# A change to a kernel

A Trainium2 kernel in raw Bass. Each change is traced through the code before it is run; then its result is given, and at the end why.

## The inputs

From the reference program:

~~~python
kernel_name = 'mk_perceiver_d1_seqx_r2_171e0f'
~~~

The reference program's inputs, by name, type and shape:

~~~text
x: float32 [16, 64, 512]
ctx_1024: float32 [16, 1601, 512]
L0_xattn_Wq: float32 [512, 512]
L0_xattn_Wk: float32 [512, 512]
L0_xattn_Wv: float32 [512, 512]
L0_xattn_Wp: float32 [512, 512]
L0_xattn_bp: float32 [512]
L0_attn_Wq: float32 [512, 512]
L0_attn_bq: float32 [512]
L0_attn_Wk: float32 [512, 512]
L0_attn_bk: float32 [512]
L0_attn_Wv: float32 [512, 512]
L0_attn_bv: float32 [512]
L0_attn_Wo: float32 [512, 512]
L0_attn_bo: float32 [512]
L0_ffn_W_fc: float32 [2048, 512]
L0_ffn_W_proj: float32 [512, 2048]
~~~

## The kernel

This version passes the check below. Parts that the changes do not touch are left out, as marked.

~~~python
import numpy as np
import concourse.bass as bass
from concourse import mybir
from contextlib import ExitStack
F32 = mybir.dt.float32
F32R = mybir.dt.float32r
ALU = mybir.AluOpType
ACT = mybir.ActivationFunctionType
AX = mybir.AxisListType
B, N, M, D = 16, 64, 1601, 512
H, DH = 16, 32
FF = 2048
P = 128
DC = D // P
MP = M + M % 2
TOK = B * N
TT = TOK // P
JT = -(-M // P)
JL = M - (JT - 1) * P
KW = 402
KC = -(-MP // KW)
KWL = MP - (KC - 1) * KW
NBLK = H * DH // P
PAIRS = H // 2
TG = -(-JT // 2)
RING = 3
PT_RING = 4
# ... lines 28 to 57 stand in the diff
assert NU % RING == 0
PV_CREDIT, EXP_CREDIT, O_CREDIT, S_CREDIT, ST_CREDIT = 8, 2, 1, 1, 16
PV_N = NBLK * TG
def kchunk(c):
    return c * KW, KW if c < KC - 1 else KWL
def jtile(t):
    return P if t < JT - 1 else JL
def prologue(nc, x, wq, wk, wv, q_dram, wk_s, wv_s, ident):
    ctx = ExitStack()
    with ctx:
        sb = lambda n, s, d=F32: ctx.enter_context(nc.sbuf_tensor(n, s, d))
        sem = lambda n: ctx.enter_context(nc.semaphore(n))
        xs = sb("p_x", [P, TT, D])
        xn = sb("p_xn", [P, TT, D])
        xnT = sb("p_xnT", [P, DC, TOK])
        wq_sb = sb("p_wq", [P, DC, D])
        wraw = sb("p_wraw", [P, 2, DC, D])
        qs = sb("p_q", [P, NBLK, 2, TOK], F32R)
        stats = sb("p_stats", [P, TT, 6])
        mv = sb("p_mv", [P, TT, 2])
        ve = sb("p_ve", [P, 5, TT])
        ps = [ctx.enter_context(nc.psum_tensor(f"p_ps{i}", [P, 512], F32)) for i in range(4)]
        x_in, wq_in, w_in = sem("p_x_in"), sem("p_wq_in"), sem("p_w_in")
        ident_ok, ln_step, root_ok, xn_ok = sem("p_ident"), sem("p_ln_step"), sem("p_root"), sem("p_xn")
        xt_ps, xt_ok, q_ps, q_hi, q_lo, q_out = (sem("p_xt_ps"), sem("p_xt_ok"), sem("p_q_ps"),
                                                 sem("p_q_hi"), sem("p_q_lo"), sem("p_q_out"))
        w_hi, w_lo = sem("p_w_hi"), sem("p_w_lo")
        block = ctx.enter_context(nc.Block())
        @block.sync
        def _(sp):
            sp.dma_start(xs[:], x.rearrange("(t p) d -> p t d", p=P)).then_inc(x_in, 16)
            sp.dma_start(wq_sb[:], wq.rearrange("(c p) e -> p c e", p=P)).then_inc(wq_in, 16)
            sp.dma_start(wraw[:, 0], wk.rearrange("(c p) e -> p c e", p=P)).then_inc(w_in, 16)
            sp.dma_start(wraw[:, 1], wv.rearrange("(c p) e -> p c e", p=P)).then_inc(w_in, 16)
            sp.wait_ge(q_lo, NBLK * 2)
# ... lines 93 to 95 left out
        def _(pool):
            pool.memset(ident[:], 0.0).then_inc(ident_ok, 1)
            pool.wait_ge(ident_ok, 1)
            pool.affine_select(out=ident[:], in_=ident[:], compare_op=ALU.not_equal, fill=1.0, base=0,
                               pattern=[[-1, P]], channel_multiplier=1).then_inc(ident_ok, 1)
        @block.vector
        def _(dve):
# ... lines 103 to 113 left out
            dve.reciprocal(ve[:, 2, :], ve[:, 1, :]).then_inc(ln_step, 1)
            dve.wait_ge(ln_step, step + 2)
            dve.tensor_tensor(ve[:, 3, :], ve[:, 2, :], ve[:, 2, :], ALU.mult).then_inc(ln_step, 1)
            dve.wait_ge(ln_step, step + 3)
            dve.tensor_tensor(ve[:, 4, :], ve[:, 3, :], ve[:, 0, :], ALU.mult).then_inc(ln_step, 1)
            dve.wait_ge(ln_step, step + 4)
            dve.tensor_scalar(ve[:, 3, :], ve[:, 4, :], -0.5, 1.5, ALU.mult, ALU.add).then_inc(ln_step, 1)
            dve.wait_ge(ln_step, step + 5)
            dve.tensor_tensor(ve[:, 4, :], ve[:, 2, :], ve[:, 3, :], ALU.mult).then_inc(ln_step, 1)
            dve.wait_ge(ln_step, step + 6)
            for t in range(TT):
                dve.tensor_scalar(xn[:, t, :], xs[:, t, :], mv[:, t, 0:1], ve[:, 4, t:t + 1],
                                  ALU.subtract, ALU.mult).then_inc(xn_ok, 1)
            for w, dst in enumerate((wk_s, wv_s)):
                dve.wait_ge(w_hi, w + 1)
                dve.tensor_tensor(dst[:, 1], wraw[:, w], dst[:, 0].bitcast(F32), ALU.subtract).then_inc(w_lo, 1)
            for n in range(NBLK * 2):
# ... lines 131 to 136 left out
        def _(act):
            act.wait_ge(ln_step, 2 * TT + 1)
            act.activation(ve[:, 1, :], ve[:, 0, :], ACT.Sqrt).then_inc(root_ok, 1)
            for w, dst in enumerate((wk_s, wv_s)):
                act.wait_ge(w_in, 32)
                act.activation(dst[:, 0], wraw[:, w], ACT.Copy).then_inc(w_hi, 1)
            for t in range(TT):
                act.wait_ge(xt_ps, t + 1)
                act.activation(xnT[:, :, t * P:(t + 1) * P],
                               ps[t % 4][:].rearrange("p (c q) -> p c q", c=DC), ACT.Copy).then_inc(xt_ok, 1)
            for n in range(NBLK * 2):
                i, half = n // 2, n % 2
                act.wait_ge(q_ps, n + 1)
                act.activation(qs[:, i, 0, half * 512:half * 512 + 512], ps[n % 4][:], ACT.Copy).then_inc(q_hi, 1)
        @block.tensor
        def _(pe):
            pe.wait_ge(ident_ok, 2)
            for t in range(TT):
# ... lines 155 to 157 left out
                for c in range(DC):
                    mm = pe.transpose(ps[t % 4][:, c * P:(c + 1) * P], xn[:, t, c * P:(c + 1) * P], ident[:])
                mm.then_inc(xt_ps, 1)
            pe.wait_ge(wq_in, 16)
            pe.wait_ge(xt_ok, TT)
            for n in range(NBLK * 2):
                i, half = n // 2, n % 2
                if n >= 4:
                    pe.wait_ge(q_lo, n - 3)
                for c in range(DC):
                    mm = pe.matmul(ps[n % 4][:], wq_sb[:, c, i * P:(i + 1) * P],
                                   xnT[:, c, half * 512:half * 512 + 512], start=(c == 0), stop=(c == DC - 1))
                mm.then_inc(q_ps, 1)
def cross_attention(nc, yT, q_dram, o_dram, wk_s, wv_s, ident):
    ctx = ExitStack()
    with ctx:
        sb = lambda n, s, d=F32: ctx.enter_context(nc.sbuf_tensor(n, s, d))
        sem = lambda n: ctx.enter_context(nc.semaphore(n))
        y_raw = sb("y_raw", [P, 2, MP])
        y_hi = sb("y_hi", [P, DC, MP], F32R)
        y_lo = sb("y_lo", [P, DC, MP], F32R)
        k_s = sb("k_s", [P, 2, 2, MP], F32R)
        v_sb = sb("v_sb", [P, JT, D])
        q_s = sb("q_s", [P, 2, NBLK * 2, P], F32R)
        prob = sb("prob", [P, P_RING, MP])
        pT = sb("pT", [P, PT_RING, 512])
        o_sb = sb("o_sb", [P, NBLK, N])
        peak = sb("peak", [P, 2, 4])
        total = sb("total", [P, 2, 4])
        s_ps = ctx.enter_context(nc.psum_tensor("s_ps", [P, KC * 512], F32))
        ring = [ctx.enter_context(nc.psum_tensor(f"ring{i}", [P, 512], F32)) for i in range(RING)]
        o_ps = ctx.enter_context(nc.psum_tensor("o_ps", [P, N], F32))
# ... lines 190 to 195 stand in the diff
        peak_step = sem("peak_step")
        bias_ok, exp_ok, norm_ok = sem("bias_ok"), sem("exp_ok"), sem("norm_ok")
# ... lines 198 to 211 stand in the diff
        def bank(u):
            return ring[(FIRST + u) % RING]
        @block.sync
        def _(sp):
            sp.sem_inc(o_stored, ST_CREDIT)
            def load(batch, c):
                sp.dma_start(y_raw[:, c % 2, :],
                             yT[bass.ds(batch, 1), c].rearrange("a p m -> (a p) m")).then_inc(y_in[c % 2], 16)
            def load_q(batch):
                for k in range(4):
                    for second in range(2):
                        g = 2 * second + k % 2
                        sp.dma_start(
                            q_s[k * DH:(k + 1) * DH, second, :, (k % 2) * N:(k % 2 + 1) * N].bitcast(F32),
                            q_dram[g * DH:(g + 1) * DH, :, bass.ds(batch * N, N)]).then_inc(q_in, 16)
            for c in range(DC):
                if c >= 2:
                    sp.wait_ge(y_lo_ok, c - 1)
                load(0, c)
            sp.wait_ge(q_zero, 1)
            load_q(0)
            def store(batch):
                sp.wait_ge(o_out, O_CREDIT + NBLK * (batch + 1))
                sp.dma_start(o_dram[:, :, bass.ds(batch * N, N)], o_sb[:]).then_inc(o_stored, 16)
            with sp.Fori(0, B - 1) as b:
                for c in range(DC):
                    sp.wait_ge(y_lo_ok, DC * (b + 1) + c - 1)
                    load(b + 1, c)
                sp.wait_ge(s_full, S_CREDIT + 2 * PAIRS * (b + 1))
                load_q(b + 1)
                store(b)
            store(B - 1)
# ... lines 244 to 272 stand in the diff
                                m = jtile(t)
# ... lines 274 to 288 stand in the diff
                        act.wait_ge(bias_ok, pair + 1)
                        dst = prob[:, p % P_RING, :]
                        act.activation(dst[:, 0:3 * KW].rearrange("p (c k) -> p c k", c=3),
                                       s_v[:, 0:3, 0:KW], ACT.Exp, bias=peak[:, p % 2, 2:3], scale=SCALE,
                                       accum_out=total[:, p % 2, 0:1]).then_inc(exp_ok, 1)
# ... lines 294 to 323 stand in the diff
        @block.vector
        def _(dve):
            def split(batch, c):
                dve.wait_ge(y_hi_ok, DC * batch + c + 1)
                dve.tensor_tensor(y_lo[:, c, :], y_raw[:, c % 2, :], y_hi[:, c, :].bitcast(F32),
                                  ALU.subtract).then_inc(y_lo_ok, 1)
            def empty_k(src, act_count, i, c):
                at, w = kchunk(c)
                dve.wait_ge(act_out, act_count)
                k0, k1 = k_s[:, i % 2, 0, at:at + w], k_s[:, i % 2, 1, at:at + w]
                dve.tensor_tensor(k0[64:P], src[0:64, 0:w], k0[0:64].bitcast(F32), ALU.subtract)
                dve.tensor_tensor(k1[0:64], src[64:P, 0:w], k1[64:P].bitcast(F32),
                                  ALU.subtract).then_inc(dve_out, 1)
            def run(batch, order, units):
                u = 0
# ... lines 339 to 345 stand in the diff
                                m = jtile(t)
# ... lines 347 to 360 stand in the diff
                        dve.tensor_reduce(peak[:, p % 2, 1:2], s_v[:, 3, 0:M - 3 * KW], AX.X,
                                          ALU.max).then_inc(peak_step, 1)
                        dve.wait_ge(peak_step, small + 2)
                        dve.tensor_scalar(peak[:, p % 2, 2:3], peak[:, p % 2, 0:1], peak[:, p % 2, 1:2],
# ... lines 365 to 385 stand in the diff
                                dve.tensor_copy(pT[0:m, (TG * i + g) % PT_RING, 0:w],
                                                bank(u)[0:m, 0:w]).then_inc(dve_out, 1)
                            u += 1
            for c in range(DC):
                split(0, c)
            for c in range(KC):
                empty_k(ring[c % RING], c + 1, 0, c)
            with dve.Fori(0, B - 1) as b:
                run(b, STEADY, UNITS)
            run(B - 1, LAST, LAST_UNITS)
        @block.tensor
        def _(pe):
            def three(out, left, right, rows, cols):
                for c in range(DC):
                    for n, (a, b) in enumerate(((0, 0), (1, 0), (0, 1))):
                        mm = pe.matmul(out, left(a, c), right(b, c),
                                       start=(c == 0 and n == 0), stop=(c == DC - 1 and n == 2))
                return mm
            y_part = (y_hi, y_lo)
            def project_k(out, i, c):
                at, w = kchunk(c)
                return three(out[:, 0:w], lambda a, d: wk_s[:, a, d, i * P:(i + 1) * P],
                             lambda a, d: y_part[a][:, d, at:at + w], P, w)
            def project_v(out, t):
                m = jtile(t)
                return three(out[0:m, :], lambda a, d: y_part[a][:, d, t * P:t * P + m],
                             lambda a, d: wv_s[:, a, d, :], m, D)
            def scores(batch, p):
                pair = PAIRS * batch + p
                for c in range(KC):
                    at, w = kchunk(c)
                    if c == 0:
                        pe.wait_ge(exp_ok, EXP_CREDIT + 2 * pair - 1)
                    if c == KC - 1:
                        pe.wait_ge(exp_ok, EXP_CREDIT + 2 * pair)
                    for part in range(2):
                        mm = pe.matmul(s_v[:, c, 0:w], q_s[:, p % 2, p // 2 * 2 + part, :],
                                       k_s[:, (p // 2) % 2, p % 2, at:at + w], start=(part == 0), stop=(part == 1))
                    if c >= KC - 2:
                        mm.then_inc(s_full, 1)
            def run(batch, order, units):
                u = 0
                number = {(x[0], x[1]): n for n, x in enumerate(units)}
                for step in order:
                    if step[0] == "V":
                        pe.wait_ge(y_lo_ok, DC * (batch + 1))
                        for t in range(JT):
                            emptied(pe, batch, units, u - RING)
# ... lines 434 to 487 stand in the diff
            for c in range(KC):
                if c >= RING:
                    pe.wait_ge(dve_out, c - RING + 1)
                project_k(ring[c % RING], 0, c).then_inc(full, 1)
            pe.wait_ge(dve_out, KC)
            with pe.Fori(0, B - 1) as b:
                run(b, STEADY, UNITS)
            run(B - 1, LAST, LAST_UNITS)
def three_passes(pe, out, left, right):
    for c in range(DC):
        for n, (a, b) in enumerate(((0, 0), (1, 0), (0, 1))):
            mm = pe.matmul(out, left(a, c), right(b, c),
                           start=(c == 0 and n == 0), stop=(c == DC - 1 and n == 2))
    return mm
def project_and_norm(nc, tag, left, w, x, xnT, rows, ident, load=None, split_hi=None, split_lo=None,
                     ready=None, bias=None):
    ctx = ExitStack()
    with ctx:
        sb = lambda n, s, d=F32: ctx.enter_context(nc.sbuf_tensor(f"{tag}_{n}", s, d))
        sem = lambda n: ctx.enter_context(nc.semaphore(f"{tag}_{n}"))
        stats, mv = sb("stats", [P, TT, 6]), sb("mv", [P, TT, 2])
        ve = sb("ve", [P, 5, TT])
        bank = [ctx.enter_context(nc.psum_tensor(f"{tag}_ps{i}", [P, 512], F32)) for i in range(8)]
        biased, added, step, var_ok, root_ok = sem("biased"), sem("added"), sem("step"), sem("var"), sem("root")
        xn_ok, full, turned, hi_ok, lo_ok = sem("xn_ok"), sem("full"), sem("turned"), sem("hi_ok"), sem("lo_ok")
        block = ctx.enter_context(nc.Block())
        xn = rows.rearrange("p (t d) -> p t d", t=TT)
        HALF = TT // 2
        @block.sync
        def _(sp):
# ... lines 518 to 520 left out
        def _(pool):
            bias(pool, biased)
        @block.vector
        def _(dve):
# ... lines 525 to 527 left out
            for half in range(2):
                tiles = range(half * HALF, (half + 1) * HALF)
                for t in tiles:
                    dve.wait_ge(biased, t + 1)
                    dve.wait_ge(full, t + 1)
                    dve.tensor_tensor(x[:, t, :], bank[t % 4][:], x[:, t, :], ALU.add).then_inc(added, 1)
# ... lines 534 to 537 left out
                first = n - HALF
                for k, t in enumerate(tiles):
                    dve.wait_ge(step, first + k + 1)
                    dve.bn_aggr(mv[:, t, :], stats[:, t, :]).then_inc(step, 1)
                    n += 1
                at = slice(half * HALF, (half + 1) * HALF)
                dve.wait_ge(step, n)
                dve.tensor_scalar_add(ve[:, 0, at], mv[:, at, 1], EPS).then_inc(var_ok, 1)
                dve.wait_ge(root_ok, half + 1)
                dve.reciprocal(ve[:, 2, at], ve[:, 1, at]).then_inc(step, 1)
                n += 1
                for out, a, b in ((3, 2, 2), (4, 3, 0)):
                    dve.wait_ge(step, n)
                    dve.tensor_tensor(ve[:, out, at], ve[:, a, at], ve[:, b, at], ALU.mult).then_inc(step, 1)
                    n += 1
                dve.wait_ge(step, n)
                dve.tensor_scalar(ve[:, 3, at], ve[:, 4, at], -0.5, 1.5, ALU.mult, ALU.add).then_inc(step, 1)
                n += 1
                dve.wait_ge(step, n)
                dve.tensor_tensor(ve[:, 4, at], ve[:, 2, at], ve[:, 3, at], ALU.mult).then_inc(step, 1)
                n += 1
                dve.wait_ge(step, n)
                for t in tiles:
                    dve.tensor_scalar(xn[:, t, :], x[:, t, :], mv[:, t, 0:1], ve[:, 4, t:t + 1],
                                      ALU.subtract, ALU.mult).then_inc(xn_ok, 1)
            for t in range(TT):
                dve.wait_ge(hi_ok, t + 1)
                dve.tensor_tensor(xnT[:, 1, :, t * P:(t + 1) * P],
                                  bank[4 + t % 4][:].rearrange("p (c q) -> p c q", c=DC),
                                  xnT[:, 0, :, t * P:(t + 1) * P].bitcast(F32), ALU.subtract).then_inc(lo_ok, 1)
        @block.scalar
        def _(act):
            if split_hi:
                split_hi(act)
            for half in range(2):
                at = slice(half * HALF, (half + 1) * HALF)
                act.wait_ge(var_ok, half + 1)
                act.activation(ve[:, 1, at], ve[:, 0, at], ACT.Sqrt).then_inc(root_ok, 1)
            for t in range(TT):
                act.wait_ge(turned, t + 1)
                act.activation(xnT[:, 0, :, t * P:(t + 1) * P],
                               bank[4 + t % 4][:].rearrange("p (c q) -> p c q", c=DC),
                               ACT.Copy).then_inc(hi_ok, 1)
        @block.tensor
        def _(pe):
            if ready:
                ready(pe)
            for t in range(TT):
                if t >= 4:
                    pe.wait_ge(added, t - 3)
                three_passes(pe, bank[t % 4][:], lambda a, c: left[:, a, c, t * P:(t + 1) * P],
                             lambda a, c: w[:, a, c, :]).then_inc(full, 1)
            for t in range(TT):
# ... lines 591 to 593 left out
                for c in range(DC):
                    mm = pe.transpose(bank[4 + t % 4][:, c * P:(c + 1) * P], xn[:, t, c * P:(c + 1) * P], ident[:])
                mm.then_inc(turned, 1)
def cross_output(nc, x, o_dram, wp, bp, att, x_sb, xnT, w_raw, w_in, attn_w, ident):
    ctx = ExitStack()
    with ctx:
        rows = ctx.enter_context(nc.sbuf_tensor("co_rows", [P, TT * D], F32))
# ... lines 601 to 603 left out
        sem = lambda n: ctx.enter_context(nc.semaphore(n))
        wp_in, o_in, x_in, bp_in = sem("wp_in"), sem("o_in"), sem("x_in"), sem("bp_in")
        split_up, split_low = sem("co_split_hi"), sem("co_split_lo")
        o_raw = rows[:].rearrange("p (c t) -> p c t", c=DC)
        def load(sp):
# ... lines 609 to 612 left out
            for n, w in enumerate(attn_w):
                sp.dma_start(w_raw[:, n], w.rearrange("(c p) e -> p c e", p=P)).then_inc(w_in[n], 16)
        def split_hi(act):
            act.wait_ge(wp_in, 16)
            act.activation(wp_s[:, 0], wp_raw[:], ACT.Copy).then_inc(split_up, 1)
            act.wait_ge(o_in, 16)
            for c in range(DC):
                act.activation(att[:, 0, c, :], o_raw[:, c, :], ACT.Copy).then_inc(split_up, 1)
# ... lines 621 to 634 left out
        project_and_norm(nc, "co", att, wp_s, x_sb, xnT, rows[:], ident, load, split_hi, split_lo, ready, bias)
def qkv(nc, xnT, w_raw, w_in, bq, bk, bv, qT, kT, v_sb):
    ctx = ExitStack()
    with ctx:
        sb = lambda n, s, d=F32: ctx.enter_context(nc.sbuf_tensor(n, s, d))
        sem = lambda n: ctx.enter_context(nc.semaphore(n))
        w_s = sb("aw_s", [P, 3, 2, DC, D], F32R)
        b_col = sb("b_col", [P, 2, NBLK])
        bv_sb = sb("bv_sb", [P, D])
        bank = [ctx.enter_context(nc.psum_tensor(f"qkv_ps{i}", [P, 512], F32)) for i in range(8)]
        b_in, bv_in, hi_ok, lo_ok = sem("b_in"), sem("bv_in"), sem("aw_hi"), sem("aw_lo")
        full, qk_out, v_out = sem("qkv_full"), sem("qk_out"), sem("v_out")
        block = ctx.enter_context(nc.Block())
        QK = 2 * NBLK * 2
        @block.sync
        def _(sp):
            for n, b in enumerate((bq, bk)):
# ... lines 652 to 654 left out
        def _(act):
            for n in range(3):
                act.wait_ge(w_in[n], 16)
                act.activation(w_s[:, n, 0], w_raw[:, n], ACT.Copy).then_inc(hi_ok, 1)
            act.wait_ge(b_in, 32)
            for u in range(QK):
                n, i, half = u // 8, u // 2 % NBLK, u % 2
                act.wait_ge(full, u + 1)
                act.activation((qT, kT)[n][:, i, half * 512:(half + 1) * 512], bank[u % 8][:], ACT.Identity,
                               bias=b_col[:, n, i:i + 1]).then_inc(qk_out, 1)
        @block.vector
        def _(dve):
# ... lines 667 to 671 left out
            for t in range(TT):
                dve.wait_ge(full, QK + t + 1)
                dve.tensor_tensor(v_sb[:, t, :], bank[(QK + t) % 8][:], bv_sb[:], ALU.add).then_inc(v_out, 1)
        @block.tensor
        def _(pe):
            for u in range(QK):
                n, i, half = u // 8, u // 2 % NBLK, u % 2
# ... lines 679 to 681 left out
                three_passes(pe, bank[u % 8][:], lambda a, c: w_s[:, n, a, c, i * P:(i + 1) * P],
                             lambda a, c: xnT[:, a, c, half * 512:(half + 1) * 512]).then_inc(full, 1)
            pe.wait_ge(lo_ok, 3)
            for t in range(TT):
                pe.wait_ge(qk_out, QK - 7 + t)
                three_passes(pe, bank[(QK + t) % 8][:], lambda a, c: xnT[:, a, c, t * P:(t + 1) * P],
                             lambda a, c: w_s[:, 2, a, c, :]).then_inc(full, 1)
def self_attention(nc, qT, kT, v_sb, alibi, wo, att, wo_s, ident):
    ctx = ExitStack()
    with ctx:
        sb = lambda n, s, d=F32: ctx.enter_context(nc.sbuf_tensor(n, s, d))
        sem = lambda n: ctx.enter_context(nc.semaphore(n))
        wo_raw = sb("wo_raw", [P, DC, D])
        al_sb = sb("al_sb", [P, 4, 4 * N])
        sc = sb("sc", [P, 2, H, N])
        ex = sb("ex", [P, 2, H, N])
        pr = sb("pr", [P, 2, H * N])
        pT = sb("sa_pT", [P, 2, H, N])
        small = sb("sa_small", [P, 2, 3, H])
        s_ps = ctx.enter_context(nc.psum_tensor("sa_s", [P, 4, 512], F32))
        t_ps = [ctx.enter_context(nc.psum_tensor(f"sa_t{i}", [P, 4, 2, N], F32)) for i in range(2)]
        o_ps = ctx.enter_context(nc.psum_tensor("sa_o", [P, 2, 512], F32))
        al_in, wo_in, wo_hi, wo_lo = sem("al_in"), sem("wo_in"), sem("wo_hi"), sem("wo_lo")
        s_full, s_out, max_ok, sub_ok, exp_ok = sem("sa_s_full"), sem("sa_s_out"), sem("sa_max"), sem("sa_sub"), sem("sa_exp")
        sum_ok, rec_ok, pr_ok = sem("sa_sum"), sem("sa_rec"), sem("sa_pr")
        turned, pT_act, pT_dve, pv_ok, o_hi, o_lo = (sem("sa_turned"), sem("sa_pT_act"), sem("sa_pT_dve"),
                                                     sem("sa_pv"), sem("sa_o_hi"), sem("sa_o_lo"))
        block = ctx.enter_context(nc.Block())
        @block.sync
        def _(sp):
            sp.dma_start(al_sb[:].rearrange("p g k -> p (g k)"), alibi.broadcast_to((P, H * N))).then_inc(al_in, 16)
            sp.dma_start(wo_raw[:], wo.rearrange("(c p) e -> p c e", p=P)).then_inc(wo_in, 16)
        @block.gpsimd
        def _(pool):
            for t in range(TT + 1):
                if t < TT:
# ... lines 718 to 721 left out
                    pool.tensor_tensor(ex[:, k], sc[:, k], small[:, k, 0, :].unsqueeze(2).broadcast_to((P, H, N)),
                                       ALU.subtract).then_inc(sub_ok, 1)
                if t >= 1:
# ... lines 725 to 728 left out
                    pool.tensor_tensor(pr[:, k].rearrange("p (h n) -> p h n", h=H), ex[:, k],
                                       small[:, k, 2, :].unsqueeze(2).broadcast_to((P, H, N)),
                                       ALU.mult).then_inc(pr_ok, 1)
        def turned_blocks(t, n):
            for a in range(2):
                for b in range(2):
                    yield (pT[b * N:(b + 1) * N, t % 2, 8 * n + a:8 * n + 8:2, :],
                           t_ps[n][a * N:(a + 1) * N, :, b, :])
        @block.vector
        def _(dve):
            dve.wait_ge(al_in, 16)
            def soft(t):
                k = t % 2
                dve.wait_ge(s_full, t + 1)
                if t >= 2:
                    dve.wait_ge(sub_ok, t - 1)
                dve.scalar_tensor_tensor(sc[:, k].rearrange("p (g i) n -> p g (i n)", g=4), s_ps[:, :, 0:4 * N],
                                         SCALE, al_sb[:], ALU.mult, ALU.add).then_inc(s_out, 1)
                dve.wait_ge(s_out, t + 1)
                dve.tensor_reduce(small[:, k, 0, :], sc[:, k], AX.X, ALU.max).then_inc(max_ok, 1)
            def normal(t):
# ... lines 750 to 753 left out
                dve.tensor_reduce(small[:, k, 1, :], ex[:, k], AX.X, ALU.add).then_inc(sum_ok, 1)
                dve.wait_ge(sum_ok, t + 1)
                dve.reciprocal(small[:, k, 2, :], small[:, k, 1, :]).then_inc(rec_ok, 1)
            def turn(t):
                for n in range(2):
                    dve.wait_ge(turned, 2 * t + n + 1)
                    dve.wait_ge(pT_act, 2 * t + n + 1)
                    if t >= 2:
                        dve.wait_ge(pv_ok, t - 1)
# ... lines 763 to 765 left out
            def low(t):
                dve.wait_ge(o_hi, t + 1)
                dst = att[:, :, :, t * P:(t + 1) * P].rearrange("p s i (b q) -> p s b i q", b=2)
                src = o_ps[:, :, 0:4 * N].rearrange("p b (i q) -> p b i q", i=4)
# ... lines 770 to 785 left out
        def _(act):
            act.wait_ge(wo_in, 16)
            act.activation(wo_s[:, 0], wo_raw[:], ACT.Copy).then_inc(wo_hi, 1)
            for t in range(TT + 2):
                if t >= 2:
# ... lines 791 to 800 left out
                    src = o_ps[:, :, 0:4 * N].rearrange("p b (i q) -> p b i q", i=4)
# ... lines 802 to 808 left out
        def _(pe):
            def scores(t):
                if t >= 1:
                    pe.wait_ge(s_out, t)
                for i in range(4):
                    for g in range(4):
                        rows = slice(g * DH, (g + 1) * DH)
                        for b in range(2):
                            at = slice(t * P + b * N, t * P + (b + 1) * N)
                            mm = pe.matmul(s_ps[b * N:(b + 1) * N, g, i * N:(i + 1) * N], qT[rows, i, at],
                                           kT[rows, i, at], start=True, stop=True)
                mm.then_inc(s_full, 1)
            def transposes(t):
                pe.wait_ge(pr_ok, t + 1)
                for n in range(2):
                    if t >= 1:
                        pe.wait_ge(pT_dve, 2 * t + n - 1)
                    for j in range(4):
                        mm = pe.transpose(t_ps[n][:, j].rearrange("p b q -> p (b q)"),
                                          pr[:, t % 2, (4 * n + j) * P:(4 * n + j + 1) * P], ident[:])
                    mm.then_inc(turned, 1)
            def weigh(t):
                pe.wait_ge(pT_dve, 2 * t + 2)
                if t >= 1:
                    pe.wait_ge(o_lo, t)
                for b in range(2):
                    rows = slice(b * N, (b + 1) * N)
                    for i in range(4):
                        for g in range(4):
                            mm = pe.matmul(o_ps[g * DH:(g + 1) * DH, b, i * N:(i + 1) * N],
                                           v_sb[rows, t, (4 * i + g) * DH:(4 * i + g + 1) * DH],
                                           pT[rows, t % 2, 4 * g + i, :], start=True, stop=True)
                mm.then_inc(pv_ok, 1)
# ... lines 842 to 847 left out
def feed_forward(nc, x_sb, xnT, w_ffn, out):
# ... lines 849 to 852 left out
    with ctx:
        sb = lambda n, s, d=F32: ctx.enter_context(nc.sbuf_tensor(n, s, d))
        sem = lambda n: ctx.enter_context(nc.semaphore(n))
        RAW, WS, HS, HB = 4, 3, 3, 3
# ... lines 857 to 863 left out
        y_ps = [ctx.enter_context(nc.psum_tensor(f"f_y{i}", [P, 512], F32)) for i in range(4)]
# ... lines 865 to 868 left out
        y_part, y_out, spike, done, stored = (sem("f_y_part"), sem("f_y_out"), sem("f_spike"), sem("f_done"),
# ... lines 870 to 873 left out
        def _(sp):
# ... lines 875 to 883 left out
        def _(act):
# ... lines 885 to 906 left out
        def _(dve):
# ... lines 908 to 915 left out
            def spikes(t):
# ... lines 917 to 919 left out
                mem, new = y, m0
                for step in range(1, STEPS):
# ... lines 922 to 929 left out
                    mem, new = nxt, new
                    new = m1 if mem is m0 else m0
# ... lines 932 to 949 left out
        def _(pe):
# ... lines 951 to 958 left out
            def project(n):
# ... lines 960 to 963 left out
                for k in range(4):
                    for m, (a, b) in enumerate(((0, 0), (1, 0), (0, 1))):
                        mm = pe.matmul(y_ps[k][:], h_s[:, n % HS, a, k * P:(k + 1) * P], w_s[:, n % WS, b, D:2 * D],
# ... lines 967 to 973 left out
def perceiver(nc, x, yT, xwq, xwk, xwv, xwp, xbp, awq, abq, awk, abk, awv, abv, awo, abo, w_ffn, alibi,
              out, q_dram, o_dram):
    ctx = ExitStack()
    with ctx:
        sb = lambda n, s, d=F32: ctx.enter_context(nc.sbuf_tensor(n, s, d))
        ident = sb("ident", [P, P])
        with nc.sbuf_tensor("wk_s", [P, 2, DC, D], F32R) as wk_s, nc.sbuf_tensor("wv_s", [P, 2, DC, D], F32R) as wv_s:
# ... lines 981 to 985 left out
        with ExitStack() as inner:
            qT = inner.enter_context(nc.sbuf_tensor("qT", [P, NBLK, TOK], F32))
            kT = inner.enter_context(nc.sbuf_tensor("kT", [P, NBLK, TOK], F32))
            v_sb = inner.enter_context(nc.sbuf_tensor("v_self", [P, TT, D], F32))
            w_in = [inner.enter_context(nc.semaphore(f"aw_in{n}")) for n in range(3)]
            with nc.sbuf_tensor("aw_raw", [P, 3, DC, D], F32) as w_raw:
# ... lines 992 to 995 left out
            with nc.sbuf_tensor("so_rows", [P, TT * D], F32) as rows, nc.sbuf_tensor("bo_sb", [P, D], F32) as bo_sb, \
                    nc.semaphore("bo_in") as bo_in:
# ... lines 998 to 1038 left out
~~~

## The check

Each version is built for the chip and then run in the instruction-level simulator with its race detector on. The run must end, and the outputs must be finite and agree with the reference within bounds. A version can fail by a data race, a semaphore race, a deadlock, NaN or inf, wrong values, a read of memory that it has not written, or a refusal by the build. The simulator fills memory that was never written with NaN and refuses most reads of bytes that still belong to an earlier tile.

## Change 1, to the kernel above

~~~diff
--- before.py
+++ after.py
@@ -28,30 +28,36 @@
 P_RING = 4
 SCALE = float(DH) ** -0.5
 EPS = 1e-5
-STEADY = [("V",), ("S", 0), ("K", 1, 0, 2), ("N", 0), ("S", 1), ("K", 1, 2, 4), ("N", 1), ("S", 2),
-          ("T", 0), ("N", 2), ("S", 3), ("K", 2, 0, 4), ("N", 3), ("S", 4), ("K", 3, 0, 4), ("N", 4),
-          ("S", 5), ("Y", 0), ("T", 1), ("N", 5), ("Y", 1), ("S", 6), ("Y", 2), ("T", 2), ("N", 6),
-          ("Y", 3), ("S", 7), ("K", 4, 0, 4), ("N", 7), ("T", 3)]
+STEADY = [("V",),
+          ("S", 0), ("K", 1, 0), ("E", 0), ("K", 1, 1), ("N", 0), ("K", 1, 2),
+          ("S", 1), ("K", 1, 3), ("E", 1), ("K", 2, 0), ("N", 1), ("K", 2, 1),
+          ("S", 2), ("K", 2, 2), ("E", 2), ("T", 0, 0, "ddd"), ("N", 2), ("K", 2, 3),
+          ("S", 3), ("T", 0, 3, "aaa"), ("E", 3), ("T", 0, 6, "d"), ("K", 3, 0), ("F", 0), ("O", 0), ("N", 3),
+          ("S", 4), ("K", 3, 1), ("E", 4), ("K", 3, 2), ("N", 4), ("K", 3, 3),
+          ("S", 5), ("T", 1, 0, "aaa"), ("E", 5), ("T", 1, 3, "ddd"), ("Y", 0), ("T", 1, 6, "a"), ("N", 5),
+          ("S", 6), ("F", 1), ("O", 1), ("T", 2, 0, "aaa"), ("Y", 1), ("E", 6), ("T", 2, 3, "ddd"), ("Y", 2),
+          ("T", 2, 6, "a"), ("N", 6),
+          ("S", 7), ("F", 2), ("O", 2), ("Y", 3), ("K", 4, 0), ("E", 7), ("K", 4, 1), ("N", 7), ("K", 4, 2),
+          ("T", 3, 0, "adadada"), ("K", 4, 3), ("F", 3), ("O", 3)]
 LAST = [s for s in STEADY if s[0] != "Y" and s[:2] != ("K", 4)]
-def ring_units(order, act, dve):
-    units = []
+def ring_units(order):
+    units, act, dve = [], 0, 0
     for step in order:
         if step[0] == "V":
-            new = [("V", t) for t in range(JT)]
+            new = [("V", t, "ad"[t % 2]) for t in range(JT)]
         elif step[0] == "K":
-            new = [("K", (step[1], c)) for c in range(step[2], step[3])]
+            new = [("K", step[1:], "d")]
         elif step[0] == "T":
-            new = [("T", (step[1], g)) for g in range(TG)]
+            new = [("T", (step[1], step[2] + n), by) for n, by in enumerate(step[3])]
         else:
             continue
-        for kind, index in new:
-            by = "dve" if kind == "K" or len(units) % 2 else "act"
-            act += kind == "K" or by == "act"
-            dve += by == "dve"
+        for kind, index, by in new:
+            act += kind == "K" or by == "a"
+            dve += by == "d"
             units.append((kind, index, by, act, dve))
     return units
-UNITS = ring_units(STEADY, 0, 0)
-LAST_UNITS = ring_units(LAST, 0, 0)
+UNITS = ring_units(STEADY)
+LAST_UNITS = ring_units(LAST)
 NU = len(UNITS)
 ACT_N, DVE_N = UNITS[-1][3], UNITS[-1][4]
 FIRST = KC
@@ -190,6 +196,7 @@
         s_v = s_ps[:].rearrange("p (c k) -> p c k", c=KC)
         y_in = [sem("y_in0"), sem("y_in1")]
         y_hi_ok, y_lo_ok, q_zero, q_in = sem("y_hi_ok"), sem("y_lo_ok"), sem("q_zero"), sem("q_in")
+        sum_ok = sem("sum_ok")
         full = sem("ring_full")
         act_out, dve_out = sem("ring_act_out"), sem("ring_dve_out")
         s_full = sem("scores_full")
@@ -198,14 +205,11 @@
         pv_ok = sem("pv_ok")
         o_out, o_stored = sem("o_out"), sem("o_stored")
         block = ctx.enter_context(nc.Block())
-        def per_batch(batch, units):
-            return {(kind, index): (u, by, FIRST + batch * ACT_N + a, FIRST + batch * DVE_N + d)
-                    for u, (kind, index, by, a, d) in enumerate(units)}
         def emptied(eng, batch, units, u):
             _, _, by, a, d = units[u] if u >= 0 else UNITS[u]
             if u < 0:
                 a, d = a - ACT_N, d - DVE_N
-            if by == "act":
+            if by == "a":
                 eng.wait_ge(act_out, FIRST + batch * ACT_N + a)
             else:
                 eng.wait_ge(dve_out, FIRST + batch * DVE_N + d)
@@ -244,29 +248,41 @@
             sp.wait_ge(o_stored, ST_CREDIT + 16 * B)
         @block.gpsimd
         def _(pool):
+            def split(batch, c):
+                pool.wait_ge(y_in[c % 2], 16 * (2 * batch + c // 2 + 1))
+                pool.tensor_scalar(y_hi[:, c, :], y_raw[:, c % 2, :], 1.0, 1.0, ALU.mult,
+                                   ALU.mult).then_inc(y_hi_ok, 1)
+            def run(batch, order, units):
+                last = max(n for n, x in enumerate(units) if x[0] == "K" and x[1][0] == NBLK - 1)
+                for step in order:
+                    if step[0] == "N":
+                        p = step[1]
+                        pool.wait_ge(sum_ok, PAIRS * batch + p + 1)
+                        pool.tensor_scalar(prob[:, p % P_RING, 0:M], prob[:, p % P_RING, 0:M],
+                                           total[:, p % 2, 3:4], 1.0, ALU.mult, ALU.mult).then_inc(norm_ok, 1)
+                    elif step[0] == "Y":
+                        if step[1] == 0:
+                            pool.wait_ge(full, FIRST + NU * batch + last + 1)
+                        split(batch + 1, step[1])
             pool.memset(q_s[:].bitcast(F32), 0.0).then_inc(q_zero, 1)
+            with pool.Fori(0, B - 1) as b:
+                run(b, STEADY, UNITS)
+            run(B - 1, LAST, LAST_UNITS)
         @block.scalar
         def _(act):
             act.sem_inc(exp_ok, EXP_CREDIT)
             act.sem_inc(o_out, O_CREDIT)
-            def split(batch, c):
-                act.wait_ge(y_in[c % 2], 16 * (2 * batch + c // 2 + 1))
-                act.activation(y_hi[:, c, :], y_raw[:, c % 2, :], ACT.Copy).then_inc(y_hi_ok, 1)
-            def empty_k(unit_no, i, c):
+            def empty_k(unit_no, src, i, c):
                 at, w = kchunk(c)
                 act.wait_ge(full, unit_no + 1)
-                src = bank_of(unit_no)
                 act.activation(k_s[0:64, i % 2, 0, at:at + w], src[0:64, 0:w], ACT.Copy)
                 act.activation(k_s[64:P, i % 2, 1, at:at + w], src[64:P, 0:w], ACT.Copy).then_inc(act_out, 1)
-            def bank_of(_):
-                return current[0]
-            current = [None]
             def run(batch, order, units):
                 u = 0
                 for step in order:
                     if step[0] == "V":
                         for t in range(JT):
-                            if units[u][2] == "act":
+                            if units[u][2] == "a":
                                 if t < 2:
                                     act.wait_ge(pv_ok, PV_CREDIT + PV_N * batch)
                                 act.wait_ge(full, FIRST + NU * batch + u + 1)
@@ -274,15 +290,12 @@
                                 act.activation(v_sb[0:m, t, :], bank(u)[0:m, :], ACT.Copy).then_inc(act_out, 1)
                             u += 1
                     elif step[0] == "K":
-                        _, i, c0, c1 = step
-                        if c0 == 0:
-                            done = {1: 0, 2: 4, 3: 8, 4: 12}[i]
-                            act.wait_ge(s_full, S_CREDIT + 2 * PAIRS * batch + done)
-                        for c in range(c0, c1):
-                            current[0] = bank(u)
-                            empty_k(FIRST + NU * batch + u, i, c)
-                            u += 1
-                    elif step[0] == "S":
+                        _, i, c = step
+                        if c == 0:
+                            act.wait_ge(s_full, S_CREDIT + 2 * PAIRS * batch + 4 * (i - 1))
+                        empty_k(FIRST + NU * batch + u, bank(u), i, c)
+                        u += 1
+                    elif step[0] == "E":
                         p = step[1]
                         pair = PAIRS * batch + p
                         act.wait_ge(pv_ok, PV_CREDIT + PV_N * batch + TG * (p // 2 - 1))
@@ -294,30 +307,27 @@
                         act.activation(dst[:, 3 * KW:M], s_v[:, 3, 0:M - 3 * KW], ACT.Exp,
                                        bias=peak[:, p % 2, 2:3], scale=SCALE,
                                        accum_out=total[:, p % 2, 1:2]).then_inc(exp_ok, 1)
-                    elif step[0] == "Y":
-                        if step[1] == 0:
-                            last = max(n for n, x in enumerate(units) if x[0] == "K" and x[1][0] == 3)
-                            act.wait_ge(full, FIRST + NU * batch + last + 1)
-                        split(batch + 1, step[1])
                     elif step[0] == "T":
-                        i = step[1]
-                        for g in range(TG):
-                            if units[u][2] == "act":
+                        _, i, g0, by = step
+                        for g in range(g0, g0 + len(by)):
+                            if units[u][2] == "a":
                                 act.wait_ge(pv_ok, PV_CREDIT + PV_N * batch + TG * i + g - PT_RING + 1)
                                 act.wait_ge(full, FIRST + NU * batch + u + 1)
                                 m, w = (P, 512) if g < TG - 1 else (JL, 256)
                                 act.activation(pT[0:m, (TG * i + g) % PT_RING, 0:w], bank(u)[0:m, 0:w],
                                                ACT.Copy).then_inc(act_out, 1)
                             u += 1
+                    elif step[0] == "O":
+                        i = step[1]
                         act.wait_ge(pv_ok, PV_CREDIT + PV_N * batch + TG * (i + 1))
                         if i == 0:
                             act.wait_ge(o_stored, ST_CREDIT + 16 * batch)
                         act.activation(o_sb[:, i, :], o_ps[:], ACT.Copy).then_inc(o_out, 1)
             for c in range(DC):
-                split(0, c)
+                act.wait_ge(y_in[c % 2], 16 * (c // 2 + 1))
+                act.activation(y_hi[:, c, :], y_raw[:, c % 2, :], ACT.Copy).then_inc(y_hi_ok, 1)
             for c in range(KC):
-                current[0] = ring[c % RING]
-                empty_k(c, 0, c)
+                empty_k(c, ring[c % RING], 0, c)
             with act.Fori(0, B - 1) as b:
                 run(b, STEADY, UNITS)
             run(B - 1, LAST, LAST_UNITS)
@@ -339,7 +349,7 @@
                 for step in order:
                     if step[0] == "V":
                         for t in range(JT):
-                            if units[u][2] == "dve":
+                            if units[u][2] == "d":
                                 if t < 2:
                                     dve.wait_ge(pv_ok, PV_CREDIT + PV_N * batch)
                                 dve.wait_ge(full, FIRST + NU * batch + u + 1)
@@ -347,14 +357,13 @@
                                 dve.tensor_copy(v_sb[0:m, t, :], bank(u)[0:m, :]).then_inc(dve_out, 1)
                             u += 1
                     elif step[0] == "K":
-                        _, i, c0, c1 = step
-                        for c in range(c0, c1):
-                            empty_k(bank(u), FIRST + batch * ACT_N + units[u][3], i, c)
-                            u += 1
+                        _, i, c = step
+                        empty_k(bank(u), FIRST + batch * ACT_N + units[u][3], i, c)
+                        u += 1
                     elif step[0] == "S":
                         p = step[1]
                         done = S_CREDIT + 2 * (PAIRS * batch + p)
-                        small = 4 * (PAIRS * batch + p)
+                        small = 3 * (PAIRS * batch + p)
                         dve.wait_ge(s_full, done + 1)
                         dve.tensor_reduce(peak[:, p % 2, 0:1], s_v[:, 0:3, 0:KW], AX.XY, ALU.max).then_inc(peak_step, 1)
                         dve.wait_ge(s_full, done + 2)
@@ -365,21 +374,18 @@
                                           -SCALE, ALU.max, ALU.mult).then_inc(bias_ok, 1)
                     elif step[0] == "N":
                         p = step[1]
-                        small = 4 * (PAIRS * batch + p)
+                        small = 3 * (PAIRS * batch + p)
                         dve.wait_ge(exp_ok, EXP_CREDIT + 2 * (PAIRS * batch + p) + 2)
                         dve.tensor_tensor(total[:, p % 2, 2:3], total[:, p % 2, 0:1], total[:, p % 2, 1:2],
                                           ALU.add).then_inc(peak_step, 1)
                         dve.wait_ge(peak_step, small + 3)
-                        dve.reciprocal(total[:, p % 2, 3:4], total[:, p % 2, 2:3]).then_inc(peak_step, 1)
-                        dve.wait_ge(peak_step, small + 4)
-                        dve.tensor_scalar(prob[:, p % P_RING, 0:M], prob[:, p % P_RING, 0:M],
-                                          total[:, p % 2, 3:4], None, ALU.mult).then_inc(norm_ok, 1)
+                        dve.reciprocal(total[:, p % 2, 3:4], total[:, p % 2, 2:3]).then_inc(sum_ok, 1)
                     elif step[0] == "Y":
                         split(batch + 1, step[1])
                     elif step[0] == "T":
-                        i = step[1]
-                        for g in range(TG):
-                            if units[u][2] == "dve":
+                        _, i, g0, by = step
+                        for g in range(g0, g0 + len(by)):
+                            if units[u][2] == "d":
                                 dve.wait_ge(pv_ok, PV_CREDIT + PV_N * batch + TG * i + g - PT_RING + 1)
                                 dve.wait_ge(full, FIRST + NU * batch + u + 1)
                                 m, w = (P, 512) if g < TG - 1 else (JL, 256)
@@ -434,54 +440,53 @@
                             project_v(bank(u), t).then_inc(full, 1)
                             u += 1
                     elif step[0] == "K":
-                        _, i, c0, c1 = step
-                        if i == NBLK:
+                        _, i, c = step
+                        if i == NBLK and c == 0:
                             pe.wait_ge(y_lo_ok, DC * (batch + 2))
-                        for c in range(c0, c1):
-                            emptied(pe, batch, units, u - RING)
-                            project_k(bank(u), i % NBLK, c).then_inc(full, 1)
-                            u += 1
+                        emptied(pe, batch, units, u - RING)
+                        project_k(bank(u), i % NBLK, c).then_inc(full, 1)
+                        u += 1
                     elif step[0] == "S":
                         p = step[1]
                         if p == 0:
                             pe.wait_ge(q_in, 128 * (batch + 1))
-                            behind = DVE_N - UNITS[NU - TG - 1][4]
-                            pe.wait_ge(dve_out, FIRST + DVE_N * batch - behind)
+                            emptied(pe, batch, units, block0_keys - NU)
                         elif p % 2 == 0:
-                            d = units[number["K", (p // 2, KC - 1)]][4]
-                            pe.wait_ge(dve_out, FIRST + DVE_N * batch + d)
+                            emptied(pe, batch, units, number["K", (p // 2, KC - 1)])
                         scores(batch, p)
                     elif step[0] == "T":
-                        i = step[1]
-                        first = u
-                        pe.wait_ge(norm_ok, PAIRS * batch + 2 * i + 2)
-                        for g in range(TG + 2):
-                            if g < TG:
-                                emptied(pe, batch, units, u - RING)
-                                for k, t in enumerate(range(2 * g, min(2 * g + 2, JT))):
-                                    m = jtile(t)
-                                    for second in range(2):
-                                        at = k * 256 + second * P
-                                        mm = pe.transpose(
-                                            bank(u)[0:m, at:at + P],
-                                            prob[:, (2 * i + second) % P_RING, t * P:t * P + m], ident[:])
-                                mm.then_inc(full, 1)
-                                u += 1
+                        _, i, g0, by = step
+                        if g0 == 0:
+                            pe.wait_ge(norm_ok, PAIRS * batch + 2 * i + 2)
+                        for g in range(g0, g0 + len(by)):
+                            emptied(pe, batch, units, u - RING)
+                            for k, t in enumerate(range(2 * g, min(2 * g + 2, JT))):
+                                m = jtile(t)
+                                for second in range(2):
+                                    at = k * 256 + second * P
+                                    mm = pe.transpose(bank(u)[0:m, at:at + P],
+                                                      prob[:, (2 * i + second) % P_RING, t * P:t * P + m], ident[:])
+                            mm.then_inc(full, 1)
+                            u += 1
                             if g >= 2:
-                                h = g - 2
-                                if h == 0:
-                                    pe.wait_ge(o_out, O_CREDIT + NBLK * batch + i)
-                                emptied(pe, batch, units, first + h)
-                                for k, t in enumerate(range(2 * h, min(2 * h + 2, JT))):
-                                    m = jtile(t)
-                                    for head in range(4):
-                                        at = k * 256 + head * N
-                                        mm = pe.matmul(
-                                            o_ps[head * DH:(head + 1) * DH, :],
-                                            v_sb[0:m, t, (4 * i + head) * DH:(4 * i + head + 1) * DH],
-                                            pT[0:m, (TG * i + h) % PT_RING, at:at + N],
-                                            start=(t == 0), stop=(t == JT - 1))
-                                mm.then_inc(pv_ok, 1)
+                                weigh(batch, units, number, i, g - 2)
+                    elif step[0] == "F":
+                        weigh(batch, units, number, step[1], TG - 2)
+                        weigh(batch, units, number, step[1], TG - 1)
+            def weigh(batch, units, number, i, g):
+                if g == 0:
+                    pe.wait_ge(o_out, O_CREDIT + NBLK * batch + i)
+                emptied(pe, batch, units, number["T", (i, g)])
+                for k, t in enumerate(range(2 * g, min(2 * g + 2, JT))):
+                    m = jtile(t)
+                    for head in range(4):
+                        at = k * 256 + head * N
+                        mm = pe.matmul(o_ps[head * DH:(head + 1) * DH, :],
+                                       v_sb[0:m, t, (4 * i + head) * DH:(4 * i + head + 1) * DH],
+                                       pT[0:m, (TG * i + g) % PT_RING, at:at + N],
+                                       start=(t == 0), stop=(t == JT - 1))
+                mm.then_inc(pv_ok, 1)
+            block0_keys = max(n for n, x in enumerate(UNITS) if x[0] == "K")
             pe.sem_inc(pv_ok, PV_CREDIT)
             pe.sem_inc(s_full, S_CREDIT)
             pe.wait_ge(y_lo_ok, DC)
~~~

### Trace

1. The diff, hunk by hunk.
- Tables: `STEADY` is finer, with new steps "E", "F", "O". `ring_units` now reads the engine letter from the step. Touches `UNITS`, `NU`, `ACT_N`, `DVE_N`.
- Semaphore `sum_ok` is added; `per_batch` goes; `emptied` tests "a".
- Pool gains `split` (y_raw to y_hi) and a `run` with the normalising of `prob` by `total[:, p % 2, 3:4]`.
- ACT: `empty_k` takes its source bank; "E" holds the exps, "T" is partial, "O" evacuates o_ps; only batch 0's split stays.
- DVE: one K chunk per step, `small` counts 3 per pair, the reciprocal signals `sum_ok`, the normalise is gone.
- PE: K by chunk, T by pieces, `weigh` split out, "F" for the last two groups.

2. Ring counts. JT = 13, JL = 65, TG = 7, KC = 4. V gives 13 units, K gives 4 x 4 = 16. T0 is ddd+aaa+d = 7, T1 and T2 are aaa+ddd+a = 7, T3 is adadada = 7, so 28. NU = 57 and 57 % 3 = 0, so `assert NU % RING == 0` holds. LAST has 53 units, and nothing follows it.

3. The first trip of `emptied`. Does batch 0 wait for something that never comes? The table ends T(3,5) d, T(3,6) a, K(4,3) d. For u = 0 the wait is on UNITS[-3]: dve_out >= 4 + DVE_N - 1 - DVE_N = 3. For u = 1: act_out >= 3. For u = 2: dve_out >= 4. The prologue gives 4 on each, and `pe.wait_ge(dve_out, KC)` stands before the loop. Score 0 uses `block0_keys - NU` = 56 - 57 = -1, which is K(4,3), the right unit. Closed.

4. Key buffers. K(1,0) overwrites slot 1, last read by pairs 6 and 7 of the previous batch: ACT waits s_full >= 1 + 16*batch. K(2,0) waits +4 (pairs 0, 1), K(3,0) +8, K(4,0) +12 (pairs 4, 5). All those scores precede the K step in PE's order. DVE's half waits `act_out`, which follows ACT's wait. Closed.

5. pT and o_ps with the split T. T(0,4) needs pv_ok 8 + 4 - 3 = 9, which is weigh(0,0), issued on PE after T(0,2). T(0,6) needs 11, which is weigh(0,2), issued after T(0,4). F(0) weighs groups 5 and 6; O(0) on ACT waits pv_ok 15 and increments o_out; weigh(1,0) waits o_out >= 2. Each engine walks the same list, and each wait points back to earlier steps, so no cycle is found. `number["T", (i, g)]` and `number["K", (i, c)]` match the tuple forms stored in units. `weigh` is defined before `run` is called. Closed.

6. y planes. Pool's Y0 overwrites y_hi after `pool.wait_ge(full, FIRST + NU * batch + last + 1)`, the K(3,3) unit, which stands before Y0 in the list; PE has then read y_hi and y_lo for this batch. DVE writes y_lo only after `y_hi_ok`. The ACT increments of y_hi_ok (1 to 4) come before Pool's, since full needs y_lo. K(4,0) waits y_lo_ok DC*(batch+2). Pool's operands are all SBUF, as GpSimd requires. Closed.

7. DVE's small steps. S gives two increments of peak_step and N one, so 3 per pair; S waits small+2 and N waits small+3. The order on DVE is S0 N0 S1 N1 through S7 N7, so the counts do not mix. The reciprocal signals `sum_ok`, and Pool waits `PAIRS * batch + p + 1`. The read-after-write of total column 3 is ordered. Closed.

8. The other direction: who holds DVE from overwriting `total[:, p % 2, 3:4]` while Pool still reads it? The normalise left DVE's queue, so DVE's own waits on `peak_step` no longer cover it. DVE's N(p+2) writes the column that Pool's N(p) reads. Pool signals the end of that read only by `norm_ok`, and the only waiter is PE's `pe.wait_ge(norm_ok, PAIRS * batch + 2 * i + 2)` at g0 == 0 of block i. (Pool's later `y_hi_ok` comes at Y0, after block 1's T has begun.)

9. N(2) against Pool N(0): before DVE's N2 stands ("T", 0, 0, "ddd"), where DVE waits `full` on units that PE makes after norm_ok >= 2. Ordered. N(3) against N(1): same wait. Ordered.

10. N(4) against Pool N(2), both column 3 of slot 0. DVE's list after N2 is K(2,3), S3, T(0,6), K(3,0), N3, S4, K(3,1), K(3,2), N4.
- T(0,6) carries norm_ok >= 2 only, so Pool N0 and N1.
- K units wait for ring banks and act_out.
- S4 waits s_full; PE's scores(4) wait exp_ok and K(2,3).
- N4 waits exp_ok >= 2 + 8 + 2 = 12, from E4. E4 waits pv_ok >= 8 + 7*(2-1) = 15, block 0 only, and bias_ok from DVE itself.
- PE's wait for norm_ok >= 4 comes at T(1,0), after S5. S5 stands after N4 in the list, and scores(5) itself wait for E4.

So no chain runs from Pool N2 to DVE's `dve.reciprocal(total[:, p % 2, 3:4], total[:, p % 2, 2:3])` of pair 4. The Trainium skill's architecture overview has each engine run its own instruction stream, synchronised only through semaphores; nothing here supplies one. The suspicion stands: a write on DVE and a scalar read on Pool of the same bytes, unordered.

11. The remaining pairs. N5 against Pool N3: T(1,3) "ddd" precedes N5 and carries norm_ok >= 4, ordered. N6 against N4: T(2,3) "ddd" precedes N6 with norm_ok >= 6, ordered. N7 against N5: same. The next batch's N0 and N1 against N6 and N7: T3's d units carry norm_ok >= 8, ordered. Only pair 4 is exposed, once in every batch, the first included.

12. The prob slots: E4 writes slot 0, released by pv_ok 15, after T0's transposes; E6 needs 22. Pool's in-place write follows exp_ok through DVE and sum_ok. These are ordered.

13. Weighing. Values would usually come out right, since Pool likely ends N2 well before DVE reaches N4. The missing edge, however, holds in the program itself, on every schedule, and a race detector that follows semaphores should flag it in batch 0. No deadlock, space or operand fault was found ahead of it. The forecast is a data race on `total[:, 0, 3:4]` between Pool's N(2) and DVE's N(4).

Verdict before the run: it fails with a data race (chance of passing: 10 in 100).

### Result

The version failed with a data race.

~~~text
RaceCondition: Single-core race (core 0)
WRITE(total) without proper synchronization with prior op READ(total) which is Pool instruction #12, but this WRITE is only synchronized with Pool instructions through #11.
Prior Instruction I-394 :  PL TensorScalarPtr wait:S[sum_ok]>=R[Pool_tmp_391] out=[dt.float32@prob_set+3204:[[6408, 128], [1, 1601]]] in=[dt.float32@prob_set+3204:[[6408, 128], [1, 1601]], dt.float32@total_set+3:[[8, 128], [1, 1]], 1] op0=AluOpType.mult reverse0=False op1=AluOpType.mult reverse1=False apply_transpose=False is_tensor_scalar_addr=False is_scalar_tensor_tensor=False is_tensor_tensor_scan=False negate_second_output=False  update:S[norm_ok]++1
Current Instruction I-1204 : DVE Reciprocal wait:S[peak_step]>=R[DVE_tmp_1201] out=[dt.float32@total_set+3:[[8, 128], [1, 1]]] in=[dt.float32@total_set+2:[[8, 128], [1, 1]]]  update:S[sum_ok]++1
~~~

## Trying a fix

Step 10 names it: DVE's I-1204 Reciprocal rewrites total column 3 while Pool's I-394 still owes its `norm_ok`. N(p) must wait for norm p-2, count `PAIRS * batch + p - 1`. Standing before the add, the wait covers column 2's reuse too.

~~~diff
--- before.py
+++ after.py
@@ -376,4 +376,6 @@
                         p = step[1]
                         small = 3 * (PAIRS * batch + p)
+                        if p >= 2:
+                            dve.wait_ge(norm_ok, PAIRS * batch + p - 1)
                         dve.wait_ge(exp_ok, EXP_CREDIT + 2 * (PAIRS * batch + p) + 2)
                         dve.tensor_tensor(total[:, p % 2, 2:3], total[:, p % 2, 0:1], total[:, p % 2, 1:2],
~~~

For p = 4 in batch 0 the wait asks for 3, which Pool's N(2) supplies. Pairs 0 and 1 stay ordered by T3's units, and the guard avoids a count of -1. Pool's N(p-2) needs only earlier steps, Y0 before N5 included, so no cycle forms. The remaining risk is a second fault, perhaps in the split moved to Pool, hidden behind this race. Chance of passing: 85 in 100.

The patched version passed the check.

The run confirms that the one added wait cures the race in the simulator; the patched version was not run on a chip. Only pair 4 lacked this order, so for pairs 2, 3 and 5 to 7 the wait repeats what T units already carry. For pair 4 it also holds back the add, which touches only columns 0 to 2 and so may overlap Pool's pair 2 normalise. Placed directly before the reciprocal, the wait would leave the add free.

## Why change 1 failed

The deciding rule is the message's, and the Trainium skill's architecture overview agrees: engines synchronise only through semaphores, and unsynchronised access is a real hazard. Before the change, normalise and reciprocal shared DVE's queue, and DVE's own waits on `peak_step` between them kept the scalar until it was read. A chip could normalise pair 2 with pair 4's reciprocal if Pool lagged; how often was not measured.

The trace in hindsight. Step 10 decided it, and step 11 rightly left only pair 4 exposed. Step 1 is too broad on `ring_units`: only the "T" units read their engine letter from the step, while "V" units take `"ad"[t % 2]` and "K" units are always "d"; the counts do not suffer. Recounted: 57 and 53 units, first ring waits 3, 3 and 4, `pv_ok` thresholds 9, 11, 15 and 22, `exp_ok` 12, and `norm_ok` 2, 4, 6 and 8 at the four blocks. The pass of the patched version settles, for the simulator, the doubts closed in steps 3 to 7 and 12, since those lines stand there unchanged and only DVE's guarded wait in "N" was added. No second fault showed.

To carry over. When an instruction moves from one engine to another, find the next writer of each operand it reads, scalars included. Where that writer is on another engine, check that a wait, direct or through a chain of waits, orders it after the moved read for every pair, since the old engine's own waits no longer cover that read. What the moved instruction writes needs the same check against its other readers and writers, and what it reads against the earlier writers.
